# A change to a kernel

A Trainium2 kernel in raw Bass. Each change is traced through the code before it is run; then its result is given, and at the end why.

## The inputs

The reference program's inputs, by name, type and shape:

~~~text
x: float32 [16, 224, 512]
ctx_1024: float32 [16, 750, 512]
L0_attn_wq: float32 [512, 512]
L0_attn_aq: float32 [16, 512]
L0_attn_bq: float32 [512, 16]
L0_attn_wk: float32 [512, 512]
L0_attn_ak: float32 [16, 512]
L0_attn_bk: float32 [512, 16]
L0_attn_wv: float32 [512, 512]
L0_attn_av: float32 [16, 512]
L0_attn_bv: float32 [512, 16]
L0_attn_wo: float32 [512, 512]
L0_attn_ao: float32 [16, 512]
L0_attn_bo: float32 [512, 16]
L0_xattn_sa_wq: float32 [512, 512]
L0_xattn_sa_bq: float32 [512]
L0_xattn_sa_wk: float32 [512, 512]
L0_xattn_sa_bk: float32 [512]
L0_xattn_sa_wv: float32 [512, 512]
L0_xattn_sa_bv: float32 [512]
L0_xattn_ln1_g: float32 [512]
L0_xattn_ln1_b: float32 [512]
L0_xattn_ca_wq: float32 [512, 512]
L0_xattn_ca_bq: float32 [512]
L0_xattn_ca_wk: float32 [512, 512]
L0_xattn_ca_bk: float32 [512]
L0_xattn_ca_wv: float32 [512, 512]
L0_xattn_ca_bv: float32 [512]
L0_xattn_ln2_g: float32 [512]
L0_xattn_ln2_b: float32 [512]
L0_xattn_fc1_w: float32 [512, 2048]
L0_xattn_fc1_b: float32 [2048]
L0_xattn_fc2_w: float32 [2048, 512]
L0_xattn_fc2_b: float32 [512]
L0_xattn_ln3_g: float32 [512]
L0_xattn_ln3_b: float32 [512]
L0_ffn_w1: float32 [2048, 512]
L0_ffn_b1: float32 [2048]
L0_ffn_w2: float32 [512, 2048]
L0_ffn_b2: float32 [512]
~~~

## The kernel

This version passes the check below. Parts that the changes do not touch are left out, as marked.

~~~python
from contextlib import ExitStack
import math
import concourse.bass as bass
from concourse import mybir
ALU = mybir.AluOpType
ACT = mybir.ActivationFunctionType
AX = mybir.AxisListType
F32 = mybir.dt.float32
F16 = mybir.dt.float16
BF16 = mybir.dt.bfloat16
P = 128
D = 512
DC = D // P
T = 224
# ... lines 15 to 17 left out
TILES = (0, T - P)
# ... lines 19 to 36 left out
ORDERS = {
    "causal": (("S1 E1 M0 M1 row S2 qka qkb S3 spill V0 residual stack M2 V1 v0a M3 E0 V2 v0b S0 V3",
                 "E1 S1 row M0 S2 store qka M1 qkb v0a S3 V0 v0b V1 E0 M2 spill ot0 stack S0 V2 ot1 M3 V3",
                 "E1 S1 S2 x0 M0 V0 qka S3 V1 qkb M1 spill S0 E0 y0a y0b x1 M2 M3 V2 v0a v0b stack y1a y1b row V3",
                 "M0 norm load E1 S1 qka M1 S2 qkb V0 V1 M2 row E0 S3 M3 S0 v0a v0b V2 spill apply V3 stack"),
               (5, 3, 2, 1)),
    "self": (("M0 S1 residual S2 E1 qka M1 S3 qkb V0 spill V1 E0 M2 M3 row S0 V2 V3 v0a v0b stack",
                 "M0 norm row M1 S1 S2 S3 qka E1 qkb v0a V0 M2 spill M3 V1 E0 v0b V2 V3 stack apply S0",
                 "x0 S1 S2 M0 E1 qka qkb V0 S3 V1 M1 E0 v0a v0b spill x1 stack V2 V3 M2 M3 S0 row",
                 "S1 store load qka E1 M0 S2 M1 V0 qkb spill V1 M2 E0 S3 v0a v0b M3 S0 V2 row V3 stack"),
               (5, 3, 2, 1)),
    "cross": (("c4 E1 S2 k0a V0 V1 M0 k0b V2 M1 S3 q row M2 S4 V3 k1a M3 residual c5 S5 k1b M4 S6 V4 S7 S8 V5 v0a M5 "
                 "E0 S9 v0b V6 S10 spill V7 load M6 splitx S11 S0 V8 v1 S1 stack V9 M7 V10 V11",
                 "S2 k0a splitc0 E1 S3 k0b norm S4 V0 q k1a M0 k1b V1 M1 spill S5 apply x0 x1 stack V2 V3 V4 M2 "
# ... lines 51 to 54 left out
                 "M4 S9 V6 v0a M5 S10 S11 V7 V8 V9 spill M6 S0 v0b stack S1 V10 v1 store M7 V11"),
# ... lines 56 to 64 left out
class Batch:
# ... lines 66 to 70 left out
    def exists(self, total):
        return self.i is not None or 0 <= self.first < total
    def val(self, f):
        v = f(self.first)
        if self.i is None:
# ... lines 76 to 79 left out
    def number(self):
        return self.first if self.i is None else self.i * 2 + self.first
# ... lines 82 to 91 left out
class WeightSplit:
# ... lines 93 to 100 left out
    def sync(self, sp):
        for n, (src, _, _) in enumerate(self.pieces):
# ... lines 103 to 115 left out
    def scalar_start(self, act):
        for n, lora in enumerate(self.loras):
            for k in range(2):
                act.dma_start(self.ab[:, n, k, :], lora[k]).then_inc(self.ab_loaded, 16)
    def scalar(self, act):
        for n, (_, hi, _) in enumerate(self.pieces):
# ... lines 122 to 137 left out
class Preparation:
    def __init__(self, sem, small, pieces, memory, sums):
        self.pieces, self.sums_at = pieces, sums
        self.loaded, self.stored = [sem("loaded0"), sem("loaded1")], [sem("stored0"), sem("stored1")]
# ... lines 142 to 149 left out
        for k, (kind, *_) in enumerate(pieces):
# ... lines 151 to 153 left out
            counts[2 + k % 2] += {"split": 32, "round": 16}.get(kind, 0)
# ... lines 155 to 157 left out
    def worked(self, k):
# ... lines 159 to 162 left out
        return self.done, self.number(k, ("split", "round")) + 1
    def stored_through(self, sp, k):
        for place in range(2):
            last = max(j for j in range(k + 1) if j % 2 == place)
            sp.wait_ge(self.stored[place], self.stores[place][last // 2] + 32)
# ... lines 168 to 170 left out
        kind = self.pieces[m][0]
# ... lines 172 to 185 left out
    def store(self, pool, k):
        kind, place = self.pieces[k][0], k % 2
        pool.wait_ge(*self.worked(k))
        if kind == "split":
            for part, to in ((self.hi, self.pieces[k][2]), (self.lo, self.pieces[k][3])):
                pool.dma_start(to, part[:, place, :].rearrange("p (c n) -> p c n", c=2)).then_inc(self.stored[place], 16)
        else:
            pool.dma_start(self.pieces[k][3], self.hi[:, place, :].rearrange("p (c n) -> p c n", c=2)
                           ).then_inc(self.stored[place], 16)
    def all_stored(self, eng):
        for place in range(2):
            eng.wait_ge(self.stored[place], self.total_stored[place])
# ... lines 198 to 215 left out
    def gpsimd(self, pool, m):
# ... lines 217 to 223 left out
        wait(pool, self.stored[place], self.stores[place][k // 2])
        if self.pieces[k][0] == "split":
# ... lines 226 to 240 left out
        self.store(pool, k)
class Memory:
    def __init__(self, nc, st):
# ... lines 244 to 266 left out
        self.x_rows, self.x_res = sb("x_rows", [P, 2, 2, D]), sb("x_res", [P, 2, 2, D])
# ... lines 268 to 303 left out
class Jobs:
    def __init__(self):
        self.number, self.jobs = {}, []
        self.full_index, self.hi_index, self.free_index = {}, {}, {}
# ... lines 308 to 310 left out
    def add(self, layer, job, moved_out, split):
        self.take_bank(layer, job)
        self.full_index[job] = len(self.full_index)
        if moved_out:
            self.free_index[job] = len(self.free_index)
        if split:
# ... lines 317 to 324 left out
class Signals:
    def __init__(self, sem):
        self.x_rows_in = [sem("x_rows_in0"), sem("x_rows_in1")]
        self.x_res_in = [sem("x_res_in0"), sem("x_res_in1")]
        self.proj_full, self.proj_hi, self.proj_free = sem("proj_full"), sem("proj_hi"), sem("proj_free")
# ... lines 330 to 339 left out
        self.yn_done, self.stored = sem("yn_done"), sem("stored")
        self.w_in, self.z_done, self.res_done = sem("w_in"), sem("z_done"), sem("res_done")
        self.yg_done, self.y_done = sem("yg_done"), sem("y_done")
# ... lines 343 to 349 left out
class Attention:
    STACK_DMAS = 4
    def __init__(self, nc, signals, index, tag, mem, jobs, x_in, kv_in, x_out, w, biases, norm, before):
        self.index, self.tag, self.mem, self.jobs, self.before = index, tag, mem, jobs, before
        self.x_in, self.kv_in, self.x_out, self.w, self.biases, self.norm = x_in, kv_in, x_out, w, biases, norm
        self.NB = x_in.shape[0]
        self.b0, self.b_end = index * self.NB, (index + 1) * self.NB
        self.cross, self.causal = kv_in is not None, before is None
        self.has_wo = self.causal
# ... lines 359 to 370 left out
        self.tile0, self.pair0 = (0, 0) if before is None else (before.tile_end, before.pair_end)
        self.tile_end = self.tile0 + G * self.NB * self.QTILES
        self.pair_end = self.pair0 + G * self.NB * self.PAIRS
# ... lines 374 to 378 left out
        if biases is not None:
            self.b_cols, self.b_cols_done = sb(f"{tag}_b_cols", [P, 2, G]), s.b_cols_done
        self.x_rows_in, self.x_res_in, self.spilled, self.stacked, self.mrow_in = (
            s.x_rows_in, s.x_res_in, s.spilled, s.stacked, s.mrow_in)
        self.proj_full, self.proj_hi, self.proj_free = s.proj_full, s.proj_hi, s.proj_free
# ... lines 384 to 387 left out
        self.yn_done, self.stored = s.yn_done, s.stored
        self.w_in, self.z_done, self.res_done = s.w_in, s.z_done, s.res_done
        self.yg_done, self.y_done, self.v_bias_in, self.gain_in = s.yg_done, s.y_done, s.v_bias_in, s.gain_in
# ... lines 391 to 394 left out
        self.order = [line.split() for line in lines]
# ... lines 396 to 399 left out
        else:
            self.UNIT_JOBS, self.LAST_K, self.LAST_V = ["qk", "v0"], "qk", "v0"
            self.HALVED = ["qk", "v0", "y0", "y1"]
            self.IN_JOBS = ["x0", "x1"]
        self.OUT_JOBS = ["ot0", "ot1", "y0", "y1"] if self.has_wo else []
        self.UNSPLIT_JOBS = ["y0", "y1"] if self.cross else ["y0", "y1", "row"]
        self.ALL_JOBS = ([] if self.cross else self.IN_JOBS) + self.OUT_JOBS + self.UNIT_JOBS + ["row"]
        self.full_index, self.hi_index, self.free_index = jobs.full_index, jobs.hi_index, jobs.free_index
    def index_job(self, kind, b, g, n):
        if kind in self.ALL_JOBS and n != "first half":
            self.jobs.add(self, (kind, b, g), not self.by_scalar(kind), kind not in self.UNSPLIT_JOBS)
    def halves_of(self, kind, b, g):
        if kind in self.HALVED:
# ... lines 413 to 418 left out
        for kind in self.UNIT_JOBS:
# ... lines 420 to 433 left out
    def back(self, b, batches):
        return self if b - batches >= self.b0 else self.before
# ... lines 436 to 445 left out
    def released(self, kind, b, g):
        if self.by_scalar(kind):
            return self.proj_hi, self.hi_index[kind, b, g] + 1
        return self.proj_free, self.free_index[kind, b, g] + 1
# ... lines 450 to 460 left out
    def last_projected(self):
        return max(self.full_index[kind, self.b_end - 1, G - 1] + 1 for kind in self.UNIT_JOBS)
    def all_projected(self, b, g):
        return max(self.free_index[kind, b, g] + 1 for kind in self.UNIT_JOBS if kind[0] in "qk")
# ... lines 465 to 467 left out
        mem, KC, NCH, KT = self.mem, self.KC, self.NCH, self.KT
        if kind in ("x0", "x1"):
            k = int(kind[1])
            return mem.xt[:, b % 2, part, 2 * k:2 * k + 2, :], P, 2 * T, dict(c=2)
        if kind in ("ot0", "ot1"):
# ... lines 473 to 488 left out
    def source(self, kind, b, g, bank):
        _, parts, n, dims = self.destination(kind, b, g, 0)
        ps = self.mem.ps_proj[0:parts, bank, 0:n]
        if dims is None:
# ... lines 493 to 497 left out
        return S_X if kind[0] in "xo" else 1.0
    def parts_of(self, kind, b, g, bank):
        hi, lo, ps = self.destination(kind, b, g, 0)[0], self.destination(kind, b, g, 1)[0], self.source(kind, b, g, bank)
        if self.biases is None or kind[0] not in "qk":
            return [(hi, lo, ps, None)]
        if kind == "qk":
            return [(hi[:, i, :], lo[:, i, :], ps[:, i, :], self.b_cols[:, i, g:g + 1]) for i in range(2)]
        which = 0 if kind == "q" else 1
        return [(hi, lo, ps, self.b_cols[:, which, g:g + 1])]
    def o_view(self, g, c0, c1):
        return self.mem.o_raw[:, g % 2, :, :].rearrange("p t (h v) -> p t h v", h=GH)[:, :, :, c0:c1]
    def sync(self, sp, kind, b, g, n):
        mem, before = self.mem, self.before
        if kind == "load":
            if before is not None:
                sp.wait_ge(self.stored, 32 * (b - self.NB + 1))
            if b >= 2 and self.back(b, 2).cross:
                sp.wait_ge(self.x_split, b - 1 - self.b0)
            elif b >= 2:
                sp.wait_ge(self.proj_full, self.full_index["x1", b - 2, 0] + 1)
            for t, q0 in enumerate(TILES):
                rows, q0 = (T // 2, t * T // 2) if self.cross else (P, q0)
                sp.dma_start(mem.x_rows[0:rows, b % 2, t, :], self.x_in[b - self.b0, q0:q0 + rows, :]
                             ).then_inc(self.x_rows_in[b % 2], 16)
        elif kind == "load c":
            if b == self.b0:
                sp.wait_ge(self.rows_clear, 1)
            wait(sp, self.c_split, 3 * (b - self.b0 - 1) + n + 1 if b > self.b0 else 0)
            rows = self.kv_in[b - self.b0]
            if n < 2:
                two = rows[2 * n * P:(2 * n + 2) * P, :].rearrange("(c p) d -> p c d", p=P)
                sp.dma_start(mem.c_rows[:, 2 * n:2 * n + 2, :], two).then_inc(self.c_rows_in[n], 16)
            else:
                for c in (4, 5):
                    n_rows = min(P, self.KT - c * P)
                    sp.dma_start(mem.c_rows[0:n_rows, c, :], rows[c * P:c * P + n_rows, :]).then_inc(self.c_rows_in[n], 16)
        elif self.cross and kind in ("x0", "x1"):
            t = int(kind[1])
            if t == 0:
                sp.wait_ge(self.x_split, b - self.b0 + 1)
                sp.wait_ge(self.proj_full, self.back(b, 2).projected(b - 2))
            to = mem.xt[:, b % 2].rearrange("p i c t -> p (i c) t")
            sp.dma_start(to[:, :, t * T // 2:(t + 1) * T // 2], mem.x_parts[:, t].rearrange("p i d -> p (i d)"),
                         transpose=True).then_inc(self.xt_in[b % 2], 16)
        elif self.cross and kind in self.IN_JOBS:
            c = int(kind[1])
            if c == 0:
                sp.wait_ge(self.proj_full, before.full_index["x1", self.b0 - 2, 0] + 1 if b == self.b0 else
                           before.last_projected() if b == self.b0 + 1 else self.projected(b - 2))
            if c % 2 == 0:
                sp.wait_ge(self.c_split, 3 * (b - self.b0) + c // 2 + 1)
            n_rows = min(P, KT_PAD - c * P)
# ... lines 550 to 564 stand in the diff
            sp.dma_start(self.spill[g % 2], mem.proj[:, g % 2, 0:2 * T + 2 * self.KT]).then_inc(self.spilled[g % 2], 16)
        elif kind == "stack":
            sp.wait_ge(self.spilled[g % 2], 16 * ((G * b + g) // 2 + 1))
            width = T + self.KT
            heads, to = self.spill[g % 2].rearrange("(h d) n -> d h n", d=HD), self.stacks[self.place(b, g)]
            for r in range(2):
                sp.dma_start(to[(1 + r) * HD:(2 + r) * HD], heads[:, :, r * width:(r + 1) * width]
                             ).then_inc(self.stacked[g % 2], 16)
            sp.dma_start(to[0:HD, :, 0:T], heads[:, :, width:width + T]).then_inc(self.stacked[g % 2], 16)
            sp.dma_start(to[0:HD, :, T:], heads[:, :, T:width]).then_inc(self.stacked[g % 2], 16)
# ... lines 575 to 587 stand in the diff
        elif kind == "v bias in":
            if before.norm is not None:
                sp.wait_ge(self.res_done, before.NB)
            sp.dma_start(mem.v_bias[:, :], self.biases[:, 2 * D:3 * D].partition_broadcast(P)).then_inc(self.v_bias_in, 16)
        elif kind == "norm in":
            if before.norm is not None:
                sp.wait_ge(self.y_done, before.NB)
            sp.dma_start(mem.gain[:, :], self.norm[0].partition_broadcast(P)).then_inc(self.gain_in, 16)
            sp.dma_start(mem.shift[:, :], self.norm[1].partition_broadcast(P)).then_inc(self.gain_in, 16)
    def transposes(self, pe, bank, n, tiles):
        for rows, chunks, at in tiles:
            for c in range(chunks):
                k = rows.shape[0]
                last = pe.transpose(self.mem.ps_proj[:, bank, c * n + at:c * n + at + k],
                                    rows[:, c * P:(c + 1) * P], self.mem.ident[0:k, 0:k])
        return last
    def split_product(self, pe, out, left, right, halves=(0, 1)):
        for c in range(DC):
            if c // (DC // 2) in halves:
                for n, (i, j) in enumerate(((0, 0), (0, 1), (1, 0))):
                    mm = pe.matmul(out, left(i, c), right(j, c), start=c == 0 and n == 0,
                                   stop=c == DC - 1 and n == 2)
        return mm
    def project(self, pe, kind, b, g, bank, n, halves):
        mem, w, KC, KT = self.mem, self.w_part, self.KC, self.KT
        xt = mem.xt[:, b % 2]
        kvt = mem.ct[b % 2] if self.cross else xt
        if kind[0] == "v":
            c0, c1 = (0, min(4, self.NCH)) if kind == "v0" else (4, self.NCH)
            col = 2 * D + g * P
            wanted = range(c0, c1)
            if kind in self.HALVED:
                wanted = wanted[:len(wanted) // 2] if n == "first half" else wanted[len(wanted) // 2:]
            for c_ in wanted:
                out = mem.ps_proj[0:KC, bank, (c_ - c0) * P:(c_ - c0 + 1) * P]
                last = self.split_product(pe, out, lambda i, c: kvt[:, i, c, c_ * KC:(c_ + 1) * KC],
                                          lambda j, c: w[j][:, c, col:col + P])
            return last
        wanted = {"q": [(0, xt, 0, T, 0)], "k0": [(D, kvt, 0, KT // 2, 0)], "k1": [(D, kvt, KT // 2, KT // 2, 0)],
                  "qk": [(0, xt, 0, T, 0), (D, xt, 0, T, T)]}[kind]
        parts = halves
        if kind == "qk":
            wanted, parts = [wanted[i] for i in halves], (0, 1)
        for w0, rows, t0, nt, at in wanted:
            col = w0 + g * P
            out = mem.ps_proj[:, bank, at:at + nt]
            last = self.split_product(pe, out, lambda i, c: w[i][:, c, col:col + P],
                                      lambda j, c: rows[:, j, c, t0:t0 + nt], halves=parts)
        return last
    def tensor(self, pe, kind, b, g, n):
        mem, QTILES, HALF = self.mem, self.QTILES, self.HALF
        KC, KT, NCH = self.KC, self.KT, self.NCH
        if kind in self.ALL_JOBS:
            bank = self.jobs.bank(kind, b, g)
            halves = (0, 1) if kind not in self.HALVED else (0,) if n == "first half" else (1,)
            if 0 in halves:
                bank_released = self.jobs.bank_released(kind, b, g)
                if bank_released is not None:
                    pe.wait_ge(*bank_released)
            if kind in ("x0", "x1"):
# ... lines 648 to 650 left out
                last = self.transposes(pe, bank, T, [(mem.x_rows[:, b % 2, t, c0:c0 + 2 * P], 2, q0)
                                                     for t, q0 in enumerate(TILES)])
            elif kind in ("ot0", "ot1"):
                pe.wait_ge(self.o_done, self.no(b, G - 1, 1, 1))
                c0 = 2 * int(kind[2]) * P
                last = self.transposes(pe, bank, T, [(mem.o[:, b % 2, t, c0:c0 + 2 * P], 2, q0)
                                                     for t, q0 in enumerate(TILES)])
            elif kind == "row":
                pe.wait_ge(self.max_done, self.tile(b, g, QTILES))
                rows = self.MAX_ROWS
                for t, q0 in enumerate(self.MAX_TILES[0:2]):
                    last = pe.transpose(mem.ps_proj[0:GH, bank, q0:q0 + rows], self.mx[0:rows, self.place(b, g), t, :],
                                        mem.ident[0:rows, 0:rows])
            elif kind in ("y0", "y1"):
                if b == self.b0:
                    pe.wait_ge(self.first_weights.w_lo_done, 8)
                pe.wait_ge(self.proj_free, self.free_index["ot1", b, 0] + 1)
                q0 = TILES[int(kind[1])]
                last = self.split_product(pe, mem.ps_proj[:, bank, :], lambda i, c: mem.ot[:, i, c, q0:q0 + P],
# ... lines 670 to 681 left out
        elif kind == "max":
# ... lines 683 to 687 left out
            if self.cross:
                h, t = n // 2, n % 2
                for half in range(2):
                    last = pe.matmul(mem.ps_qk[:, half, 0:KT // 2], qs[0:96, h, TILES[t]:TILES[t] + P],
                                     ks[0:96, h, half * KT // 2:(half + 1) * KT // 2], start=True, stop=True)
            else:
# ... lines 694 to 698 left out
                for t, q0 in enumerate(self.MAX_TILES[0:2]):
                    last = pe.matmul(out[:, t, 0:keys[t]], qs[0:96, n, q0:q0 + rows], ks[0:96, n, 0:keys[t]],
                                     start=True, stop=not self.causal)
                    if self.causal:
                        last = pe.matmul(out[:, t, q0:q0 + rows], mem.mask_eye[:, 0:rows], mem.mask_q[:, 0:rows],
# ... lines 704 to 727 left out
        elif kind == "values":
# ... lines 729 to 731 left out
            if n == 0:
                pe.wait_ge(self.proj_free, self.free_index[self.LAST_V, b, g] + 1)
            pe.wait_ge(self.lo_done, self.pair(b, g, n + 1))
            h, c0 = n // (NCH // 2), 2 * (n % (NCH // 2))
            for c in (c0, c0 + 1):
                for t, q0 in enumerate(TILES):
                    at = (c - c0) * T + q0
# ... lines 739 to 743 left out
                    for k, (left, cols) in enumerate(both if c == 0 else both[::-1]):
# ... lines 745 to 749 left out
    def scalar(self, act, kind, b, g, n):
        mem, HALF = self.mem, self.HALF
        if n == "first half":
            return
        if kind in self.ALL_JOBS and self.by_scalar(kind):
# ... lines 755 to 758 left out
        elif kind in self.ALL_JOBS and kind not in self.UNSPLIT_JOBS:
# ... lines 760 to 762 left out
            for hi, _, ps, bias in self.parts_of(kind, b, g, self.jobs.bank(kind, b, g)):
                if bias is None:
# ... lines 765 to 783 left out
    def vector(self, dve, kind, b, g, n):
        mem, before = self.mem, self.before
        if n == "first half":
            return
        if kind in self.ALL_JOBS and not self.by_scalar(kind):
            bank = self.jobs.bank(kind, b, g)
            if kind[0] == "y":
                t = int(kind[1])
                dve.wait_ge(self.proj_full, self.full_index[kind, b, g] + 1)
                if t == 0:
                    wait(dve, self.yn_done, 2 * b)
                    dve.wait_ge(self.x_res_in[b % 2], 32 * (b // 2 + 1))
                dve.scalar_tensor_tensor(mem.z[:, t, :], mem.ps_proj[:, bank, :], 1.0 / S_STACK, mem.x_res[:, b % 2, t, :],
                                         ALU.mult, ALU.add).then_inc(self.proj_free, 1)
            elif kind == "row":
                dve.wait_ge(self.proj_full, self.full_index[kind, b, g] + 1)
                wait(dve, self.mrow_in[g % 2], 16 * ((G * b + g) // 2))
                dve.tensor_scalar(self.mrow[:, g % 2, :], mem.ps_proj[0:GH, bank, 0:T], -1.0 / S_QK, LIFT,
                                  ALU.mult, ALU.add).then_inc(self.proj_free, 1)
            else:
                dve.wait_ge(self.proj_hi, self.hi_index[kind, b, g] + 1)
                for hi, lo, ps, bias in self.parts_of(kind, b, g, bank):
                    if bias is None:
# ... lines 807 to 809 left out
                last.then_inc(self.proj_free, 1)
# ... lines 811 to 814 left out
                h, t = n // 2, n % 2
                dve.tensor_reduce(self.mx[:, at, t, h:h + 1], mem.ps_qk[:, :, 0:self.KT // 2], AX.XY, ALU.max
                                  ).then_inc(self.max_done, 1)
            else:
                rows = self.MAX_ROWS
                dve.tensor_reduce(self.mx[0:rows, at, :, n], mem.ps_qk[0:rows, n % 2, 0:2 * T].rearrange("p (t k) -> p t k", t=2),
                                  AX.X, ALU.max).then_inc(self.max_done, 1)
        elif kind == "scores":
            dve.wait_ge(self.exp_done, self.pair(b, g, n + 1))
            cols = slice(0, self.P_COLS)
            dve.tensor_tensor(mem.p_lo[0:self.KC, n % 4, cols], mem.ps_st[0:self.KC, self.st_bank(b, g, n), cols],
                              mem.p_hi[0:self.KC, n % 4, cols], ALU.subtract).then_inc(self.lo_done, 1)
        elif kind == "evacuate" and n == 1:
            dve.wait_ge(self.pv_evac, self.no(b, g, 2, 2))
            wait(dve, self.o_done, self.no(b, g, 1, -1))
            dve.reciprocal(mem.rden[:, g % 2, :, :].unsqueeze(3), self.o_view(g, HD, HD + 1)).then_inc(self.rden_done, 1)
        elif kind == "norm":
            if self.has_wo:
                dve.wait_ge(self.proj_free, self.free_index["y1", b, 0] + 1)
            else:
                dve.wait_ge(self.z_done, b - self.NB + 1)
            for t in range(2):
                dve.bn_stats(self.stats[:, t, :], mem.z[:, t, :]).then_inc(self.stats_done, 1)
            wait(dve, self.yn_done, 2 * b)
            dve.wait_ge(self.stats_done, 2 * b + 2)
            for t in range(2):
                dve.bn_aggr(self.mv[:, t, :], self.stats[:, t, :]).then_inc(self.mv_done, 1)
        elif kind == "set slot":
            if g >= 2:
                dve.wait_ge(self.pv_done, before.pair_end)
            elif g == 1 or n == 1:
                dve.wait_ge(self.proj_full, before.last_projected())
            if n == 0:
                dve.memset(self.ks(b, g)[96:97], S_QK).then_inc(self.slots_set, 1)
            else:
                dve.memset(self.vs(b, g)[:, :, :, HD:HD + 1], S_STACK).then_inc(self.slots_set, 1)
        elif kind == "clear rows":
            dve.memset(mem.c_rows[96:P, 5, :], 0.0).then_inc(self.rows_clear, 1)
        elif kind == "apply":
            dve.wait_ge(self.rstd_done, b + 1)
            if self.norm is None:
                wait(dve, self.stored, 32 * b)
            else:
                wait(dve, self.y_done, b - self.NB)
            for t in range(2):
                dve.tensor_scalar((mem.y if self.norm is None else mem.yn)[:, t, :], mem.z[:, t, :], self.mv[:, t, 0:1],
# ... lines 861 to 867 stand in the diff
            rows = mem.x_rows[0:T // 2, b % 2, :, :]
            pool.tensor_scalar(rows, rows, S_X, 1.0, ALU.mult, ALU.mult).then_inc(self.x_hi_done, 1)
            pool.wait_ge(self.x_hi_done, 2 * at + 1)
            pool.tensor_scalar(mem.x_parts[:, :, 0, :], rows, 1.0, 1.0, ALU.mult, ALU.mult).then_inc(self.x_hi_done, 1)
            pool.wait_ge(self.x_hi_done, 2 * at + 2)
            pool.tensor_tensor(mem.x_parts[:, :, 1, :], rows, mem.x_parts[:, :, 0, :], ALU.subtract
                               ).then_inc(self.x_split, 1)
        elif kind == "split c":
            chunks = slice(2 * n, 2 * n + 2)
            pool.wait_ge(self.c_rows_in[n], (16 if n < 2 else 32) * (at + 1))
            if at >= 1:
                pool.wait_ge(self.ct_in[(b - 1) % 2], 96 * ((at - 1) // 2 + 1))
            rows = mem.c_rows[:, chunks, :]
            pool.tensor_scalar(rows, rows, S_X, 1.0, ALU.mult, ALU.mult).then_inc(self.c_hi_done, 1)
            pool.wait_ge(self.c_hi_done, 6 * at + 2 * n + 1)
            pool.tensor_scalar(mem.c_parts[:, chunks, 0, :], rows, 1.0, 1.0, ALU.mult, ALU.mult).then_inc(self.c_hi_done, 1)
            pool.wait_ge(self.c_hi_done, 6 * at + 2 * n + 2)
            pool.tensor_tensor(mem.c_parts[:, chunks, 1, :], rows, mem.c_parts[:, chunks, 0, :], ALU.subtract
                               ).then_inc(self.c_split, 1)
        elif kind == "evacuate" and n == 1:
            u = G * b + g
            pool.wait_ge(self.pv_evac, self.no(b, g, 2, 2))
            wait(pool, self.o_done, u)
            pool.tensor_tensor(mem.o_sum[:, :, :, :], self.o_view(g, 0, HD), self.o_view(g, HD + 1, VW), ALU.add
                               ).then_inc(self.osum_done, 1)
            pool.wait_ge(self.osum_done, u + 1)
            pool.wait_ge(self.rden_done, u + 1)
            if g == 0 and b >= 2:
                if self.back(b, 2).has_wo:
                    pool.wait_ge(self.proj_full, self.full_index["ot1", b - 2, 0] + 1)
                else:
                    pool.wait_ge(self.z_done, b - 2 - self.NB + 1)
            out = mem.o[:, b % 2, :, g * P:(g + 1) * P].rearrange("p t (h d) -> p t h d", h=GH)
            pool.tensor_tensor(out, mem.o_sum[:, :, :, :],
                               mem.rden[:, g % 2, :, :].unsqueeze(3).to_broadcast([P, 2, GH, HD]),
                               ALU.mult).then_inc(self.o_done, 1)
            if g == 1 and self.biases is not None:
                if at == 0:
                    pool.wait_ge(self.v_bias_in, 16 * self.index)
                pool.wait_ge(self.x_res_in[b % 2], 32 * (b // 2 + 1))
                pool.tensor_tensor(mem.x_res[:, b % 2, :, :], mem.x_res[:, b % 2, :, :],
                                   mem.v_bias[:, :].unsqueeze(1).to_broadcast([P, 2, D]), ALU.add
                                   ).then_inc(self.res_done, 1)
            if g == G - 1 and not self.has_wo:
                pool.wait_ge(self.o_done, u + 1)
                pool.wait_ge(self.res_done, b - self.NB + 1)
                wait(pool, self.yn_done, 2 * b)
                pool.tensor_tensor(mem.z[:, :, :], mem.o[:, b % 2, :, :], mem.x_res[:, b % 2, :, :], ALU.add
                                   ).then_inc(self.z_done, 1)
        elif kind == "norm":
# ... lines 918 to 921 left out
        elif kind == "apply" and self.norm is not None:
            pool.wait_ge(self.yn_done, 2 * b + 2)
            if at == 0:
                pool.wait_ge(self.gain_in, 32 * self.index)
            wait(pool, self.stored, 32 * b)
            pool.tensor_tensor(mem.yn[:, :, :], mem.yn[:, :, :], mem.gain[:, :].unsqueeze(1).to_broadcast([P, 2, D]),
                               ALU.mult).then_inc(self.yg_done, 1)
            pool.wait_ge(self.yg_done, b - self.NB + 1)
            pool.tensor_tensor(mem.y[:, :, :], mem.yn[:, :, :], mem.shift[:, :].unsqueeze(1).to_broadcast([P, 2, D]),
                               ALU.add).then_inc(self.y_done, 1)
class FeedForward:
    ROWS = 2 * P
    FC, FB = FF // P, FF // 512
    def __init__(self, sem, mem, jobs, cross, x_in, x_skip, x_out, fc1, fc2, bit1, bit2, bit_biases, norm, b1_cols, b2_in,
                 w_mean):
        self.mem, self.jobs, self.cross = mem, jobs, cross
        self.x_in, self.x_skip, self.x_out = (a.rearrange("b t d -> (b t) d").rearrange("(n t) d -> n t d", t=self.ROWS)
                                              for a in (x_in, x_skip, x_out))
        self.NB = self.x_in.shape[0]
        self.last = self.NB - 1
        self.fc1, self.fc2, self.bit1, self.bit2, self.bit_biases, self.norm = fc1, fc2, bit1, bit2, bit_biases, norm
# ... lines 943 to 950 left out
        self.skip_in, self.skip_done, self.stored = sem("skip_in"), sem("skip_done"), sem("stored")
# ... lines 952 to 955 left out
        self.c_full, self.z_done, self.d_full, self.z2_done = sem("c_full"), sem("z_done"), sem("d_full"), sem("z2_done")
# ... lines 957 to 964 left out
    def views(self, mem):
# ... lines 966 to 979 left out
        self.skip_rows, self.z, self.y = mem.x_res[:, 0], mem.z, mem.y
# ... lines 981 to 1001 left out
    def x5(self, b):
        return self.mem.x_res[:, 1] if b < self.last else self.x_rows[:, 1 - b % 2]
    def step(self, b):
        def of(kind, at, tiles=(0, 1), n=0):
            return self, kind, at, tiles, n
        now, late, later, soon = 0 <= b < self.NB, 0 <= b - 1 < self.NB, 0 <= b - 2 < self.NB, b + 1 < self.NB
        if 0 < b and soon:
            yield of("load", b + 1)
        for n in range(self.FC // 2):
# ... lines 1011 to 1017 left out
            if late and n < len(chain) and chain[n] is not None:
# ... lines 1019 to 1061 left out
        yield from (of(kind, 0) for kind in ("norm5", "apply5", "x5", "x_scale", "x_round", "xq in"))
# ... lines 1063 to 1079 left out
        if kind in self.F_JOBS:
            if n == 0:
                self.jobs.take_bank(self, (kind, b, 0))
        elif kind in self.G_JOBS:
# ... lines 1084 to 1102 left out
    def sync(self, sp, kind, b, tiles, n):
        cross = self.cross
        if kind == "f1 in":
            sp.wait_ge(cross.c_split, 3 * cross.NB)
            for inputs in (cross.inputs_in(cross.b_end - 1, kind)[0] for kind in ("q", "k0")):
                sp.wait_ge(*inputs)
            sp.wait_ge(cross.proj_full, cross.projected(cross.b_end - 2))
# ... lines 1110 to 1112 left out
        elif kind == "f2 in":
            sp.wait_ge(cross.proj_full, cross.last_projected())
            sp.wait_ge(cross.pv_done, cross.pair(cross.b_end - 1, 2, 0))
# ... lines 1116 to 1124 left out
        elif kind == "vectors in":
            sp.wait_ge(cross.y_done, 2 * cross.NB)
            for dst, src in ((self.mem.gain, self.norm[0]), (self.mem.shift, self.norm[1]), (self.bb1, self.bit_biases[0]),
                             (self.bb2, self.bit_biases[1])):
                sp.dma_start(dst[:, :], src.partition_broadcast(P)).then_inc(self.vectors_in, 16)
        elif kind == "load":
            if b < 2:
                sp.wait_ge(cross.x_split, cross.NB)
            else:
                sp.wait_ge(self.z_done, 2 * (b - 1))
            sp.wait_ge(cross.stored, 32 * (cross.b0 + (self.ROWS * (b + 1) - 1) // T + 1))
            for t in range(2):
                sp.dma_start(self.x_rows[:, b % 2, t, :], self.x_in[b, t * P:(t + 1) * P, :]).then_inc(self.x_rows_in[b % 2], 16)
        elif kind == "skip":
            if b == 0:
                sp.wait_ge(cross.z_done, 2 * cross.NB - 1)
# ... lines 1141 to 1155 left out
        elif kind == "apply6":
            for t in tiles:
                sp.wait_ge(self.y_dve, self.done("y_dve", kind, b, t))
                sp.dma_start(self.x_out[b, t * P:(t + 1) * P, :], self.y[:, t, :]).then_inc(self.stored, 16)
    def tensor(self, pe, kind, b, tiles, n):
        mem, ROWS, FB, FC = self.mem, self.ROWS, self.FB, self.FC
        if kind in self.F_JOBS:
# ... lines 1163 to 1173 left out
            else:
# ... lines 1175 to 1181 left out
                for c in range(n % 2 * 2, n % 2 * 2 + 2):
                    for k, (w, x) in enumerate(((0, 0), (0, 1), (1, 0))):
# ... lines 1184 to 1187 left out
        elif kind in self.C0_PARTS or kind == "c1":
# ... lines 1189 to 1194 left out
            if t == 0 and chunks[0] == 0:
# ... lines 1196 to 1198 left out
                else:
                    pe.wait_ge(self.z_done, 2 * b)
            for c in chunks:
                for k, (x, w) in enumerate(((0, 0), (0, 1), (1, 0))):
# ... lines 1203 to 1206 left out
        elif kind in self.G_JOBS:
# ... lines 1208 to 1219 left out
        elif kind in ("d0", "d1"):
            t = tiles[0]
            if b == 0 and t == 0:
                pe.wait_ge(self.w2_in, 16 * len(self.w2_pieces))
                pe.wait_ge(self.cross.pv_evac, self.cross.no(self.cross.b_end, 0, 2, 0))
# ... lines 1225 to 1231 left out
        mem, ROWS, FB = self.mem, self.ROWS, self.FB
        if kind[0] == "f" and kind[1] != "x" and n < 3:
            return
        if kind in self.F_JOBS:
# ... lines 1236 to 1293 left out
    def vector(self, dve, kind, b, tiles, n):
        mem, FB, z = self.mem, self.FB, self.z
        if kind[0] == "f" and kind[1] != "x" and n < 3:
            return
        if kind in self.F_JOBS:
# ... lines 1299 to 1304 left out
        elif kind == "z":
# ... lines 1306 to 1309 left out
            if b == 0:
                dve.wait_ge(self.cross.yn_done, 2 * self.cross.b_end)
            elif t == 0:
                dve.wait_ge(self.x_dve, self.done("x_dve", "x_round", b - 1, 1))
            dve.scalar_tensor_tensor(z[:, t, :], mem.ps_c[:, t, :], UNSPLIT, self.x_rows[:, b % 2, t, :], ALU.mult, ALU.add
                                     ).then_inc(self.z_done, 1)
        elif kind == "norm3":
            dve.wait_ge(self.z_done, 2 * b + tiles[-1] + 1)
# ... lines 1318 to 1333 left out
        elif kind == "x_scale":
            dve.wait_ge(self.x_act, self.done("x_act", "x5", b, tiles[0]))
            self.scales(dve, 0, self.x_dve, self.begun("x_dve", kind, b, tiles[0], 0), self.x_pool,
                        self.done("x_pool", kind, b, tiles[0]), 1, tiles)
        elif kind == "x_round":
            at = slice(tiles[0], tiles[-1] + 1)
            for t in tiles:
                last = dve.tensor_scalar(z[:, t, :], self.x5(b)[:, t, :], self.to_int[:, 0, t:t + 1], MAGIC, ALU.mult, ALU.add)
            self.link(dve, last, self.x_dve, self.begun("x_dve", kind, b, tiles[0], 1))
            dve.tensor_scalar(self.xq[:, at, :], z[:, at, :], MAGIC, 127.0, ALU.subtract, ALU.min).then_inc(self.x_dve, 1)
        elif kind in self.G_JOBS:
            k, t = int(kind[1]), tiles[0]
            cols = slice(512 * (k % FB), 512 * (k % FB + 1))
            if b == 0 and k == 0:
                dve.wait_ge(self.vectors_in, 64)
            dve.wait_ge(self.g_full, self.g_index[kind, b, t] + 1)
            dve.scalar_tensor_tensor(self.hg[t][:, cols], mem.ps_g[:, self.g_bank(kind, b, t), :], self.to_real[:, 0, t:t + 1],
                                     self.bb1[:, cols], ALU.mult, ALU.add).then_inc(self.g_free, 1)
        elif kind[0:4] == "gelu":
            k, t = int(kind[4]), tiles[0]
            dve.wait_ge(self.gelu_done, 2 * FB * b + k + 1)
            dve.tensor_reduce(self.top[:, t, k % FB:k % FB + 1], self.hg[t][:, 512 * (k % FB):512 * (k % FB + 1)], AX.X,
                              ALU.max, apply_absolute_value=True).then_inc(self.h_dve, 1)
        elif kind == "h_scale":
            at, t = slice(tiles[0], tiles[-1] + 1), tiles[-1]
            first = self.begun("h_dve", kind, b, t, 0)
            dve.wait_ge(self.h_dve, self.done("h_dve", f"gelu{FB * t + FB - 1}", b, t))
            self.link(dve, dve.tensor_reduce(self.peak[:, 1, at], self.top[:, at, :], AX.X, ALU.max), self.h_dve, first + 1)
            dve.wait_ge(self.squares_done, 2 * FB * b + FB * t + FB)
            self.scales(dve, 1, self.h_dve, first + 1, self.h_pool, self.done("h_pool", kind, b, t), FB, tiles)
        elif kind == "h_round":
            for t in tiles:
                last = dve.tensor_scalar(self.hg[t], self.hg[t], self.to_int[:, 1, t:t + 1], MAGIC, ALU.mult, ALU.add)
            self.link(dve, last, self.h_dve, self.begun("h_dve", kind, b, tiles[0], 1))
            for t in tiles:
                last = dve.tensor_scalar(self.hq[t], self.hg[t], MAGIC, 127.0, ALU.subtract, ALU.min)
            last.then_inc(self.h_dve, 1)
        elif kind == "z2":
            t = tiles[0]
            dve.wait_ge(self.d_full, 2 * b + t + 1)
            if b > 0:
                dve.wait_ge(self.y_dve, self.done("y_dve", "apply6", b - 1, t))
            dve.scalar_tensor_tensor(self.z2[:, t, :], mem.ps_d[:, t, :], self.to_real[:, 1, t:t + 1], self.x5(b)[:, t, :],
                                     ALU.mult, ALU.add).then_inc(self.z2_done, 1)
        elif kind == "last":
            dve.wait_ge(self.y_pool, self.done("y_pool", "bias2", b, tiles[0]))
# ... lines 1380 to 1385 stand in the diff
        at = slice(tiles[0], tiles[-1] + 1)
        self.link(pool, pool.tensor_scalar(self.ve[:, which, at], self.mv[:, which, at, 1], EPS, None, ALU.add), chain,
                  first + 1)
        pool.tensor_tensor(self.rstd[:, which, at], self.ve[:, which, at], self.mem.neghalf[:, 0:len(tiles)], ALU.pow
                           ).then_inc(chain, 1)
    def gpsimd(self, pool, kind, b, tiles, n):
        mem, at, t0 = self.mem, slice(tiles[0], tiles[-1] + 1) if tiles else None, tiles[0] if tiles else None
        def rows_of(vector):
            return vector[:, :].unsqueeze(1).to_broadcast([P, len(tiles), D])
        if kind == "skip add":
            pool.wait_ge(self.skip_in, 32 * (b + 1))
            if b == 0:
                pool.wait_ge(self.vectors_in, 64)
            pool.tensor_tensor(self.skip_rows, self.skip_rows, rows_of(mem.shift), ALU.add).then_inc(self.skip_done, 1)
        elif kind == "x bias":
            pool.wait_ge(self.x_rows_in[b % 2], 32 * (b // 2 + 1))
            pool.wait_ge(self.f_full, self.f_number("fx1", b) + 1)
            if b == 0:
                pool.wait_ge(self.b2_in, 16)
            pool.tensor_tensor(self.x_rows[:, b % 2], self.x_rows[:, b % 2], rows_of(mem.b2_row), ALU.add
                               ).then_inc(self.x_biased, 1)
        elif kind == "norm3":
            pool.wait_ge(self.x_dve, self.done("x_dve", kind, b, t0))
            self.root(pool, 0, self.x_pool, self.begun("x_pool", kind, b, t0, 0), tiles)
        elif kind == "apply3":
            pool.wait_ge(self.x_dve, self.done("x_dve", kind, b, t0))
            self.link(pool, pool.tensor_tensor(self.z[:, at, :], self.z[:, at, :], rows_of(mem.gain), ALU.mult), self.x_pool,
                      self.begun("x_pool", kind, b, t0, 1))
            pool.wait_ge(self.skip_done, b + 1)
            pool.tensor_tensor(self.z[:, at, :], self.z[:, at, :], self.skip_rows[:, at, :], ALU.add).then_inc(self.x_pool, 1)
        elif kind == "norm5":
            pool.wait_ge(self.x_dve, self.done("x_dve", kind, b, t0))
            self.root(pool, 1, self.x_pool, self.begun("x_pool", kind, b, t0, 0), tiles)
        elif kind == "x_scale":
            pool.wait_ge(self.x_dve, self.begun("x_dve", kind, b, t0, 2))
            pool.tensor_tensor(self.rms[:, 0, at], self.ms[:, 0, at], mem.neghalf[:, 0:len(tiles)], ALU.pow
                               ).then_inc(self.x_pool, 1)
        elif kind == "h_scale":
            pool.wait_ge(self.h_dve, self.begun("h_dve", kind, b, t0, 3))
            pool.tensor_tensor(self.rms[:, 1, at], self.ms[:, 1, at], mem.neghalf[:, 0:len(tiles)], ALU.pow
                               ).then_inc(self.h_pool, 1)
        elif kind == "bias2":
            pool.wait_ge(self.z2_done, 2 * b + tiles[-1] + 1)
            pool.tensor_tensor(self.z2[:, at, :], self.z2[:, at, :], rows_of(self.bb2), ALU.add).then_inc(self.y_pool, 1)
        elif kind == "last":
            pool.wait_ge(self.y_dve, self.done("y_dve", kind, b, t0))
            self.root(pool, 2, self.y_pool, self.begun("y_pool", kind, b, t0, 0), tiles)
def pipeline(nc, sems, x, ctx, x1, x2, x3, out, attn, loras, sa_parts, sa_bias, ln1, ca_parts, ca_bias, ln2, f1_parts, fc1_b,
# ... lines 1434 to 1437 left out
    with st:
        mem, jobs, signals = Memory(nc, st), Jobs(), Signals(sem)
        causal = Attention(nc, signals, 0, "causal", mem, jobs, x, None, x1, attn, None, None, None)
        own = Attention(nc, signals, 1, "self", mem, jobs, x1, None, x2, sa_parts, sa_bias, ln1, causal)
        cross = Attention(nc, signals, 2, "cross", mem, jobs, x2, ctx, x3, ca_parts, ca_bias, ln2, own)
        layers, NB = [causal, own, cross], x.shape[0]
        pieces = []
        for n, d in enumerate(attn):
# ... lines 1446 to 1456 left out
        def resolve(b, g=0):
            b, g = b + g // G, g % G
            return (layers[b // NB], b, g) if 0 <= b < NB * len(layers) else None
        def step(layer, b, g):
            turn = None
            if layer.index < 2 and g in PREP_GROUPS[layer.index]:
                turns = PREP_GROUPS[layer.index]
                turn = layer.index * NB * len(PREP_GROUPS[0]) + (b - layer.b0) * len(turns) + turns.index(g)
            table = causal if layer is own and b == own.b0 else layer
            if layer is own and b == own.b0 + 1 and g == 1:
                yield causal, "store", b - 2, 0, 0
            for token in table.order[g]:
# ... lines 1469 to 1494 left out
                elif token == "residual":
                    at, what = (layer, b, 0), (token, 0)
                else:
                    at, what = resolve(b - (2 if token == "store" and table is causal else 1)), (token, 0)
                if at is None or layer is own and at[0] is cross or layer is cross and b == cross.b0 and kind == "E" and at[0] is own:
                    continue
                if token in causal.OUT_JOBS and at[0] is not causal:
                    continue
                if token == "stack" and turn is not None and turn < len(prep) + 2:
# ... lines 1504 to 1530 left out
        def spread(work, among):
            for n, event in enumerate(among):
                yield from work[n * len(work) // len(among):(n + 1) * len(work) // len(among)]
                yield event
        def change():
            b0 = cross.b0
            loads = {(-3, 0): [("load", 0, 0), ("load c", 0, 0)], (-3, 1): [("load c", 0, 1), ("split x", 0, 0)],
                     (-3, 2): [("load c", 0, 2), ("split c", 0, 0)], (-3, 3): [("split c", 0, 1), ("load c", 1, 0)],
                     (-2, 0): [("split c", 0, 2), ("load c", 1, 1), ("load", 1, 0)], (-2, 1): [("load c", 1, 2)]}
# ... lines 1540 to 1556 left out
            yield cross, "split x", b0 + 1, 0, 0
            for n in range(3):
                yield cross, "split c", b0 + 1, 0, n
# ... lines 1560 to 1567 left out
        def turnover():
            def of(kind, b, *tiles):
                return ffn, kind, b, tiles, 0
            last = cross.b_end - 1
# ... lines 1572 to 1575 left out
            at = [n for n, event in enumerate(events) if event[1] == "c0 part 0"][0]
            first, rest = [of("fx0", 0, 0, 1), of("fx1", 0, 0, 1)] + events[:at], events[at:]
            steps = [list(step(cross, last, g)) for g in (1, 2, 3)]
            rows = [n for n, event in enumerate(steps[1]) if event[1] == "row"][0]
# ... lines 1580 to 1587 left out
            yield cross, "norm", last, 0, 0
            yield from parts[3:5]
            yield cross, "apply", last, 0, 0
            yield cross, "store", last, 0, 0
# ... lines 1592 to 1596 left out
        for b in range(NB):
            for g in range(G):
                events += step(causal, b, g)
                if (b, g) == (6, 0):
                    events += [(None, "second weights", 0, 0, 0), (own, "v bias in", own.b0, 0, 0),
                               (own, "norm in", own.b0, 0, 0)]
        for b in range(own.b0, own.b_end - 3):
# ... lines 1604 to 1609 left out
        last = cross.b_end - 1
        for b in range(cross.b0, cross.b_end):
            for g in range(G):
# ... lines 1613 to 1615 left out
                if (b, g) == (cross.b0, G - 1):
                    events.append((cross, "norm in", cross.b0, 0, 0))
        events += turnover()
        for b in range(1, ffn.NB):
            events += ffn.step(b)
        for layer, kind, b, g, n in events:
            if layer is not None:
# ... lines 1623 to 1625 left out
        def _(sp):
            for layer, kind, b, g, n in events:
                if layer is not None:
# ... lines 1629 to 1639 left out
                elif kind == "third weights":
                    preparation.stored_through(sp, 11)
                    sp.wait_ge(causal.proj_free, causal.free_index["y1", NB - 1, 0] + 1)
                    cross.sync(sp, "weights in", cross.b0, 0, 0)
            sp.wait_ge(signals.stored, 32 * NB * len(layers))
            sp.wait_ge(ffn.stored, 32 * ffn.NB)
        @block.tensor
        def _(pe):
            pe.wait_ge(const_pool, 1)
            pe.wait_ge(const_dve, 1)
            for layer, kind, b, g, n in events:
                if layer is not None:
# ... lines 1652 to 1655 left out
        def _(act):
            weights.scalar_start(act)
            act.wait_ge(const_dve, 1)
            for layer, kind, b, g, n in events:
                if layer is not None:
# ... lines 1661 to 1664 left out
        def _(dve):
            for slot in mem.stacks:
                dve.memset(slot[96:97, :, T:], S_QK)
            for n, slot in enumerate(mem.values):
                last = dve.memset(slot[:, :, :, HD:HD + 1], S_STACK)
            last.then_inc(const_dve, 1)
            for layer, kind, b, g, n in events:
                if layer is not None:
# ... lines 1673 to 1684 left out
        def _(pool):
# ... lines 1686 to 1701 left out
            for layer, kind, b, g, n in events:
                if (kind, b, n) == ("split c", cross.b0, 0):
                    preparation.all_stored(pool)
                if layer is not None:
# ... lines 1706 to 1710 left out
def decoder_layer(nc, x, ctx, attn, loras, sa, sa_bias, ln1, ca, ca_bias, ln2, fc1, fc1_b, fc2, fc2_b, ln3,
# ... lines 1712 to 1722 left out
    split, add, round_ = [], [], []
    for mats, parts in ((sa, sa_parts), (ca, ca_parts)):
        for n, m in enumerate(mats):
            for c in (0, 2):
                split.append(("split", in_rows(m)[:, c:c + 2, :],
                              *(p.rearrange("p (c n) -> p c n", c=DC)[:, c:c + 2, 512 * n:512 * (n + 1)] for p in parts),
                              S_WEIGHT))
    for n in range(FF // 512):
        for c in (0, 2):
            split.append(("split", in_rows(fc1)[:, c:c + 2, 512 * n:512 * (n + 1)], *(p[:, n, c:c + 2, :] for p in f1_parts),
                          S_W))
    for c in range(0, FF // P, 2):
        split.append(("split", in_rows(fc2)[:, c:c + 2, :],
                      *(p.rearrange("p (c n) -> p c n", n=D)[:, c:c + 2, :] for p in f2_parts), S_W))
    for which, (m, to) in enumerate(((in_rows(bit1), w1), (in_rows(bit2), w2))):
# ... lines 1738 to 1741 left out
    prep = split + add + [("mean", n) for n in range(5)] + round_
# ... lines 1743 to 1755 left out
        return nc.dram_tensor(name, a.shape, mybir.dt.from_np(a.dtype), kind="ExternalInput").ap()
# ... lines 1757 to 1777 left out
~~~

## The check

Each version is built for the chip and then run in the instruction-level simulator with its race detector on. The run must end, and the outputs must be finite and agree with the reference within bounds. A version can fail by a data race, a semaphore race, a deadlock, NaN or inf, wrong values, a read of memory that it has not written, or a refusal by the build. The simulator fills memory that was never written with NaN and refuses most reads of bytes that still belong to an earlier tile.

## Change 1, to the kernel above

~~~diff
--- before.py
+++ after.py
@@ -550,15 +550,6 @@
             to = mem.ct[b % 2].rearrange("p i c k -> p (i c) k")
             sp.dma_start(to[:, :, c * P:c * P + n_rows], mem.c_parts[0:n_rows, c].rearrange("p i d -> p (i d)"),
                          transpose=True).then_inc(self.ct_in[b % 2], 16)
-        elif kind == "residual":
-            if before is not None:
-                sp.wait_ge(self.stored, 32 * (b - self.NB + 1))
-            if b >= 2 and self.back(b, 2).has_wo:
-                sp.wait_ge(self.proj_free, self.free_index["y1", b - 2, 0] + 1)
-            elif b >= 2:
-                sp.wait_ge(self.z_done, b - 2 - self.NB + 1)
-            for t, q0 in enumerate(TILES):
-                sp.dma_start(mem.x_res[:, b % 2, t, :], self.x_in[b - self.b0, q0:q0 + P, :]).then_inc(self.x_res_in[b % 2], 16)
         elif kind == "spill":
             sp.wait_ge(self.proj_free, self.all_projected(b, g))
             wait(sp, self.stacked[g % 2], self.stack_count(b, g, 0))
@@ -575,13 +566,6 @@
         elif kind == "row":
             sp.wait_ge(*self.released(kind, b, g))
             sp.dma_start(self.qs(b, g)[96:97], self.mrow[:, g % 2, :]).then_inc(self.mrow_in[g % 2], 16)
-        elif kind == "store":
-            if self.norm is None:
-                sp.wait_ge(self.yn_done, 2 * b + 2)
-            else:
-                sp.wait_ge(self.y_done, b - self.NB + 1)
-            sp.dma_start(self.x_out[b - self.b0, 0:P, :], mem.y[:, 0, :]).then_inc(self.stored, 16)
-            sp.dma_start(self.x_out[b - self.b0, P:T, :], mem.y[2 * P - T:P, 1, :]).then_inc(self.stored, 16)
         elif kind == "weights in":
             for n in range(2):
                 sp.dma_start(self.w_part[n], self.w[n].rearrange("p (c n) -> p c n", c=DC)).then_inc(self.w_in, 16)
@@ -861,7 +845,23 @@
                                   self.rstd[:, t:t + 1], ALU.subtract, ALU.mult).then_inc(self.yn_done, 1)
     def gpsimd(self, pool, kind, b, g, n):
         mem, at = self.mem, b - self.b0
-        if kind == "split x":
+        if kind == "residual":
+            if self.before is not None:
+                pool.wait_ge(self.stored, 32 * (b - self.NB + 1))
+            if b >= 2 and self.back(b, 2).has_wo:
+                pool.wait_ge(self.proj_free, self.free_index["y1", b - 2, 0] + 1)
+            elif b >= 2:
+                pool.wait_ge(self.z_done, b - 2 - self.NB + 1)
+            for t, q0 in enumerate(TILES):
+                pool.dma_start(mem.x_res[:, b % 2, t, :], self.x_in[b - self.b0, q0:q0 + P, :]).then_inc(self.x_res_in[b % 2], 16)
+        elif kind == "store":
+            if self.norm is None:
+                pool.wait_ge(self.yn_done, 2 * b + 2)
+            else:
+                pool.wait_ge(self.y_done, b - self.NB + 1)
+            pool.dma_start(self.x_out[b - self.b0, 0:P, :], mem.y[:, 0, :]).then_inc(self.stored, 16)
+            pool.dma_start(self.x_out[b - self.b0, P:T, :], mem.y[2 * P - T:P, 1, :]).then_inc(self.stored, 16)
+        elif kind == "split x":
             pool.wait_ge(self.x_rows_in[b % 2], 32 * (b // 2 + 1))
             if at >= 1:
                 pool.wait_ge(self.xt_in[(b - 1) % 2], 32 * ((at - 1) // 2 + 1))
@@ -1380,6 +1380,8 @@
             self.row_stats(dve, self.z2, 2, self.y_dve, self.begun("y_dve", kind, b, tiles[0], 0), tiles)
         elif kind == "apply6":
             dve.wait_ge(self.y_pool, self.done("y_pool", "last", b, tiles[0]))
+            if b == 0:
+                dve.wait_ge(self.cross.stored, 32 * self.cross.b_end)
             wait(dve, self.stored, 32 * b)
             self.normalize(dve, self.y, self.z2, 2, tiles).then_inc(self.y_dve, 1)
     def root(self, pool, which, chain, first, tiles):
~~~

### Trace

1. The hunks, in order.
   - Hunk 1 removes the `residual` branch from `Attention.sync`. It loaded `x_res[:, b % 2]`, incremented `x_res_in[b % 2]` by 2×16, and waited on `stored` plus `proj_free` or `z_done`.
   - Hunk 2 removes `store` from `sync`. It read `mem.y`, wrote `x_out`, and incremented `stored` by 2×16 behind `yn_done` or `y_done`.
   - Hunk 3 puts both branches at the head of `Attention.gpsimd`, with the same waits and slices but issued by `pool`.
   - Hunk 4 makes DVE's `apply6` at b == 0 wait for `cross.stored` ≥ 32·`b_end`.

2. Legality of the operands. `pool.dma_start` is already used by `Preparation.store`. The copies run DRAM to SBUF and SBUF to DRAM, with no transpose and no PSUM. The Trainium skill's DMA page says transpose must be issued from SP or ACT, while plain DMAs may come from GpSimd, where all 16 engines post the increment. So each DMA adds 16, each batch adds 32, and the waits of 32 per batch keep their arithmetic. In `gpsimd`, `self.before` replaces the local name `before`, which that function does not define. Every other name is an attribute, a local or parameter of `gpsimd`, or a module constant.

3. Can one of Pool's new waits depend on a later Pool event? `store` is the first suspect, since `y_done` is Pool's own increment.
   - Causal: `norm` and `apply` of b-1 stand in line g=3 of step b, and `store` takes b-2 in line g=1. Batch 0 is applied in step 1 g=3 and stored in step 2 g=1. The wait is `yn_done` ≥ 2, from DVE.
   - Batch 6 (the number 8 for NB is assumed for the arithmetic) is stored in step 8 g=1, because step `own.b0` uses the causal table.
   - Batch 7 is applied in step 8 g=3, then stored by `yield causal, "store", b - 2` at step 9 g=1.
   - Self: `apply` is in g=1 and `store` in g=3, both for b-1.
   - Cross: `apply` is in line g=1. The printed last line holds `store`, and the turnover yields `apply` and then `store` for the last batch.

   Each printed store follows its apply. The handover inside `change()` is left out.

4. Does `residual` stall Pool against itself? Its token uses the current batch in g=0.
   - b=0: no wait applies. b=2 waits for `y1` of batch 0, which runs in step 1 g=2.
   - b=8: `stored` ≥ 32 is causal batch 0, stored in step 2, and `back(8, 2)` is causal, so the other wait is for `y1` of 6, run in step 7.
   - b=9: `y1` of 7 ran in step 8 g=2.
   - b=10: `z_done` ≥ 10-2-8+1 = 1. Pool itself issues it at the g=3 evacuation of batch 8, whose `E1` token falls in the following group, in step 9 g=0 at the latest. That is a step earlier.
   - b=16: `stored` ≥ 288 is own batch 8, stored in step 9 g=3.
   - The last, b=23, waits for `z_done` of 21, long past.

   Pool's consumer, `pool.wait_ge(self.x_res_in[b % 2], ...)` at g == 1, comes after the g=0 load. No cycle arises among these events.

5. Does `x_res` stay protected? Batch b+2 overwrites the slot of b. In causal, the reader is DVE's `scalar_tensor_tensor`, whose `y1` increments `proj_free`, and the residual waits for exactly that. Afterwards the last reader is Pool's add into `mem.z`, which increments `z_done`; the wait is again on that semaphore, not on Pool's program order. The GpSimd page warns that consecutive Pool instructions are no barrier between cores, so the semaphore is what matters, and it is there.

6. Can increments of different batches be confused? For `x_res_in`, the load of b+2 is issued only after a reader of b, which had waited for 32·(b//2+1). The two pairs of increments do not overlap. For `stored`, the next contents of `mem.y` need `wait(dve, self.stored, 32 * b)` or Pool's `wait(pool, self.stored, 32 * b)`, so store b starts after stores 0..b-1 have landed. FFN's `stored` is a separate semaphore. Each semaphore now has one issuing engine.

7. Does Pool's `store` see finished data? For the normalized layers, the add into `mem.y` increments `y_done`, and the store waits for b-NB+1: batch 8 waits 1, batch 23 waits 16. A Pool-queue DMA reading Pool's output is thus ordered by completion.

8. SP loses the removed waits. Which later SP work leaned on them?
   - `load` has its own `stored` wait, plus `x_split` or `proj_full`.
   - `v bias in` waits for `res_done`, and `norm in` for `y_done`, in the cross case. In the own case nothing earlier uses gain or bias.
   - `spill`, `stack` and `row` wait for `proj_free`, `spilled` and `released`.
   - FFN `load` waits for 32·(16+2) at b=0, which also covers all of x1 and x2.
   - `vectors in` waits for `cross.y_done` ≥ 16, and `skip` for `z_done` ≥ 15, the last reader of slot 0.

   Parts of FFN `sync` are left out, so nothing is concluded about them.

9. `mem.y` at the handover to FFN. DVE's `apply6` writes `self.y`, which is `mem.y`, while the last cross store, now on Pool's queue, may still be reading it. Could the write overtake the read? FFN loads wait for only part of the stores early on, 18 and then 19 batches. Hunk 4 closes it: 32·24 = 768 is the full count, so both DMAs of batch 23 have landed. Later batches follow in DVE order. The cross store is issued in the turnover, ahead of the `ffn.step` loop, so this wait points backward too.

10. DRAM readers of stored rows. Own and cross `load` stay on SP with `stored`; `residual` on Pool carries its own `stored` wait; FFN `load` covers its rows by `(ROWS*(b+1)-1)//T + 1`, which for the last b (6) is 1791//224+1 = 8, all of x3. SP's closing waits for `signals.stored` and `ffn.stored` remain.

11. Weighing. No printed line gives a cycle, a race or a wrong count. The riskiest new access is the Pool-queued read of `mem.y` by the last cross store against FFN's `apply6`, closed by `dve.wait_ge(self.cross.stored, 32 * self.cross.b_end)`. What remains open is an omitted SP line that leaned on a removed wait, or an omitted handover event order. The forecast is a pass.

Verdict before the run: it passes the check (chance of passing: 83 in 100).

### Result

The version passed the check. It also gave the right result on a Trainium2 chip.

## Why change 1 passed

A near version failed with a data race:

~~~text
RaceCondition: Single-core race (core 0)
WRITE(at_y) without proper synchronization with prior op READ(at_y) that updates at_stored to 1520, but this WRITE only waited on at_stored >= 1504. The prior op is SDMA packets on SWDGE queue 0 (qPoolDynamic) engines 0,1,2,3,4,5,6,7,8,9,10,11,12,13,14,15 (#324 on engine 0).
Prior Instruction I-67023 :  PL DMACopy wait:S[at_y_done]>=32 out=[dt.float32@x3_set+1720320:[[512, 128], [1, 512]]] in=[dt.float32@at_y_set:[[1024, 128], [1, 512]]] queue=qPoolDynamic mode=Copy oob_is_err=True cce_op=AluOpType.bypass single_packet=False ant_dge_precooked=False  update:S[at_stored]+=16
[cut]
~~~

From that version to this one:

~~~diff
--- before.py
+++ after.py
@@ -1381,4 +1381,6 @@
         elif kind == "apply6":
             dve.wait_ge(self.y_pool, self.done("y_pool", "last", b, tiles[0]))
+            if b == 0:
+                dve.wait_ge(self.cross.stored, 32 * self.cross.b_end)
             wait(dve, self.stored, 32 * b)
             self.normalize(dve, self.y, self.z2, 2, tiles).then_inc(self.y_dve, 1)
~~~

The easiest place to break is the reuse of `mem.y` at the handover. The last cross `store` reads `mem.y` by DMA, now from Pool's queue; the feed-forward `apply6` then overwrites it, since `self.y` is `mem.y`. In `apply6`, `wait(dve, self.stored, 32 * b)` tests the feed-forward's own semaphore and at b == 0 asks for nothing.

The added `dve.wait_ge(self.cross.stored, 32 * self.cross.b_end)` closes it. The near version differs only by this wait. Its x3 offset, 1720320, is 15·224·512, and its `y_done` wait is 32, so NB is 16 and `b_end` is 48. The last batch, 47, starts from 32·47 = 1504; its first DMA raises the count to 1520, its second to 1536. The write was ordered only after 1504, the level at which that batch's own `apply` could refill `mem.y`. The cut message does not print the writer; it is likely `apply6`. The new wait asks for 1536, so both reads have landed.

The rule is the DMA page's: only the full completion count shows that a DMA has finished; the message applies it to `at_stored`. In the kernel before the change the store sat on SP's queue, and the printed lines do not show what ordered this pair there.

The trace in hindsight. The forecast was right, and step 9 decided it: it named this pair and the closing line.

NB was a guess, and the message shows 16. So these values are false:
- Step 3, "the number 8 for NB is assumed": 16; the causal batches end at 15, so its batches 6 and 7 become 14 and 15, and its steps 8 and 9 become 16 and 17.
- Step 7, "batch 8 waits 1, batch 23 waits 16": batch 16 waits 1, batch 47 waits 32.
- Step 8, "32·(16+2)": 32·(32+2) = 1088; "`cross.y_done` ≥ 16": 32; "`z_done` ≥ 15": 31.
- Step 9, "18 and then 19 batches": 34, then 35; "32·24 = 768" and "batch 23": 32·48 = 1536 and batch 47.
- Step 10, "the last b (6), 1791//224+1 = 8": b = 13, 3583//224+1 = 16.

Step 4's batch and step numbers from its b=8 line on shift likewise, and its 288 becomes 544; its order holds. The pass settles the doubts left over omitted SP lines and handover order.

To carry over. When a store moves to another DMA queue, find the next writer of its source buffer, especially where another layer reuses that buffer under its own semaphore, and check that the writer is ordered after the store's full completion.
